# A change to a kernel

A Trainium2 kernel in Tile for eight cores. Each change is traced through the code before it is run; then its result is given, and at the end why.

## The inputs

From the reference program:

~~~python
kernel_name = 'mk_adaln_d1_jaxref_r8_dc4506'
_drawn_inputs = setup_float32
def setup_float32(seed: int=0):
    np.random.seed(seed)
    _w = jnp.asarray
    def _L0_attn_setup():
        import jax, jax.numpy as jnp
        import numpy as np
        HEADS = 16
        KV_HEADS = 4
        DIM_HEAD = 128
        DIM = 256
        ROPE_BASE = 10000.0
        def rotate_half(t):
            t1, t2 = jnp.split(t, 2, axis=-1)
            return jnp.concatenate((-t2, t1), axis=-1)
        def apply_rotary(t, cos, sin):
            return t * cos + rotate_half(t) * sin
        key = jax.random.key(0)
        ks = jax.random.split(key, 6)
        b, n = (4, 128)
        s = 1.0 / np.sqrt(DIM)
        x = jax.random.normal(ks[0], (b, n, DIM), dtype=jnp.float32)
        Wq = jax.random.normal(ks[1], (DIM, HEADS * DIM_HEAD), dtype=jnp.float32) * s
        Wk = jax.random.normal(ks[2], (DIM, KV_HEADS * DIM_HEAD), dtype=jnp.float32) * s
        Wv = jax.random.normal(ks[3], (DIM, KV_HEADS * DIM_HEAD), dtype=jnp.float32) * s
        Wo = jax.random.normal(ks[4], (HEADS * DIM_HEAD, DIM), dtype=jnp.float32) * s
        head_scale = 1.0 + 0.02 * jax.random.normal(ks[5], (1, HEADS, 1, 1), dtype=jnp.float32)
        return {'x': x, 'Wq': Wq, 'Wk': Wk, 'Wv': Wv, 'Wo': Wo, 'head_scale': head_scale}
    _L0_attn_in = _L0_attn_setup()
    def _L0_ffn_setup():
        import jax, jax.numpy as jnp
        import numpy as np
        TOP_K = 4
        key = jax.random.key(0)
        ks = jax.random.split(key, 5)
        H, I, E = (256, 96, 32)
        s = 0.02
        return {'hidden_states': jax.random.normal(ks[0], (1, 128, H), jnp.float32), 'router_w': jax.random.normal(ks[1], (E, H), jnp.float32) * s, 'gate_w': jax.random.normal(ks[2], (E, I, H), jnp.float32) * s, 'up_w': jax.random.normal(ks[3], (E, I, H), jnp.float32) * s, 'down_w': jax.random.normal(ks[4], (E, H, I), jnp.float32) * s}
    _L0_ffn_in = _L0_ffn_setup()
    _L0_c = _w((lambda *s: np.random.randn(*s).astype(np.float32) * 0.05)(4, 256))
    _L0_wmod = _w((lambda *s: np.random.randn(*s).astype(np.float32) * 0.05)(256, 6 * 256) * 256 ** (-0.5))
    _d = {'L0_attn_x': _L0_attn_in['x'], 'L0_attn_Wq': _L0_attn_in['Wq'], 'L0_attn_Wk': _L0_attn_in['Wk'], 'L0_attn_Wv': _L0_attn_in['Wv'], 'L0_attn_Wo': _L0_attn_in['Wo'], 'L0_attn_head_scale': _L0_attn_in['head_scale'], 'L0_ffn_router_w': _L0_ffn_in['router_w'], 'L0_ffn_gate_w': _L0_ffn_in['gate_w'], 'L0_ffn_up_w': _L0_ffn_in['up_w'], 'L0_ffn_down_w': _L0_ffn_in['down_w'], 'L0_c': _L0_c, 'L0_wmod': _L0_wmod}
    _x0 = _d['L0_attn_x']
    _d['L0_attn_x'] = jax.random.normal(jax.random.fold_in(jax.random.key(0), 1), (4, 1024, 256), dtype=_x0.dtype)
    del _x0
    return _d
def setup_float32(seed=0):
    import zlib
    import numpy as np
    out = dict(_drawn_inputs(seed))
    spreads = {}
    factors = {'L0_attn_head_scale': 8.0,
     'L0_ffn_router_w': 8.0,
     'L0_ffn_gate_w': 8.0,
     'L0_ffn_up_w': 8.0,
     'L0_ffn_down_w': 8.0}
    for name, (base, spread) in spreads.items():
        noise = np.random.default_rng([zlib.crc32(name.encode()), seed]).standard_normal(out[name].shape)
        drawn = base * np.exp(spread * noise) if base else spread * noise
        out[name] = jnp.asarray(drawn.astype(out[name].dtype))
    for name, factor in factors.items():
        out[name] = (out[name] * factor).astype(out[name].dtype)
    return out
def setup_inputs():
    return {k: jnp.asarray(v).astype(jnp.bfloat16) for k, v in setup_float32(0).items()}
~~~

## The kernel

This version passes the check below.

~~~python
import numpy as np
import ml_dtypes
import concourse.bass as bass
import concourse.tile as tile
from concourse import mybir
BF = mybir.dt.bfloat16
F32 = mybir.dt.float32
FH = mybir.dt.float16
ACTF = mybir.ActivationFunctionType
OP = mybir.AluOpType
GROUPS = [list(range(8))]
CORES = ("core_a", "core_b", "hbm")
def input_shard_spec():
    return {
        "L0_attn_x": (("core_a", "core_b"), None, None),
        "L0_c": (("core_a", "core_b"), None),
        "L0_ffn_gate_w": (CORES, None, None),
        "L0_ffn_up_w": (CORES, None, None),
        "L0_ffn_down_w": (CORES, None, None),
    }
def _consts():
    ident = np.eye(128, dtype=np.float32)
    k = np.arange(128)[:, None]
    q = np.arange(128)[None, :]
    tri = (k <= q).astype(np.float32)
    masks = np.stack([np.ones((128, 128), np.float32), tri, np.zeros((128, 128), np.float32)], axis=1)
    inv = 1.0 / 10000.0 ** (np.arange(0, 128, 2, dtype=np.float32) / 128.0)
    fr = np.arange(1024, dtype=np.float32)[None, :] * inv[:, None].astype(np.float32)
    cos = np.concatenate([np.cos(fr), np.cos(fr)], 0)
    sin = np.concatenate([np.sin(fr), -np.sin(fr)], 0)
    small = np.concatenate([ident, masks.reshape(128, 384)], 1)
    table = np.concatenate([ident, cos, sin], 1)
    return small.astype(ml_dtypes.bfloat16), table.astype(np.float16)
def kernel(tc, ins, outs):
    nc = tc.nc
    out = outs[0]
    x, c = ins["L0_attn_x"], ins["L0_c"]
    Wq, Wk, Wv, Wo = (ins["L0_attn_" + n] for n in ("Wq", "Wk", "Wv", "Wo"))
    hs, rw = ins["L0_attn_head_scale"], ins["L0_ffn_router_w"]
    gw, uw, dw, wmod = ins["L0_ffn_gate_w"], ins["L0_ffn_up_w"], ins["L0_ffn_down_w"], ins["L0_wmod"]
    V, S, P, T = nc.vector, nc.scalar, nc.gpsimd, nc.tensor
    small_np, table_np = _consts()
    small_d = nc.inline_tensor(small_np, name="small_consts")
    table_d = nc.inline_tensor(table_np, name="rope_table")
    half = V.partition_id() % 2
    from contextlib import ExitStack
    with ExitStack() as st:
        con = st.enter_context(tc.sbuf_pool(name="con", bufs=1))
        wk = st.enter_context(tc.sbuf_pool(name="wk", bufs=3))
        ps = st.enter_context(tc.psum_pool(name="ps", bufs=3))
        dr = st.enter_context(tc.tile_pool(name="dr", bufs=1, space=bass.MemoryType.DRAM))
        mhalf = con.tile([128, 8], F32, name="mhalf")
        P.memset(mhalf[:], -0.5)
        warm = con.tile([128, 1], F32, name="warm")
        P.memset(warm[:], 1.0)
        P.tensor_tensor(warm[:], warm[:], mhalf[:, 0:1], OP.pow)
        xs = con.tile([128, 8, 256], BF, name="xs")
        xv = x[0].rearrange("(t p) f -> p t f", p=128)
        nc.sync.dma_start(out=xs[:, 0:4], in_=xv[:, 0:4])
        cT = con.tile([128, 2], BF, name="cT")
        nc.scalar.dma_start(out=cT[:], in_=c[0].rearrange("(k p) -> p k", p=128), allow_slow_non_contiguous=True)
        nc.sync.dma_start(out=xs[:, 4:8], in_=xv[:, 4:8])
        setup = con.tile([128, 6144], BF, name="setup", tag="D")
        wm = setup[:, 0:3072].rearrange("p (k n) -> p k n", k=2)
        wmv = wmod[:, :].rearrange("(k p) n -> p k n", p=128)
        nc.scalar.dma_start(out=wm[:, :, 0:512], in_=wmv[:, :, 0:512])
        tab0 = con.tile([128, 2176], FH, name="tab0")
        ident = tab0[:, 0:128]
        tab = tab0[:, 128:2176].rearrange("p (a n) -> p a n", a=2)
        nc.sync.dma_start(out=tab0[:, 0:128], in_=table_d[:, 0:128])
        wks = con.tile([128, 2, 512], BF, name="wks")
        nc.sync.dma_start(out=wks[:], in_=Wk[:, :].rearrange("(k p) n -> p k n", p=128))
        wqs = con.tile([128, 2, 2048], BF, name="wqs", tag="A")
        wqv = Wq[:, :].rearrange("(k p) n -> p k n", p=128)
        nc.scalar.dma_start(out=wqs[:, :, 0:512], in_=wqv[:, :, 0:512])
        nc.sync.dma_start(out=tab0[:, 128:2176], in_=table_d[:, 128:2176])
        wvs = con.tile([128, 2, 512], BF, name="wvs")
        nc.scalar.dma_start(out=wvs[:], in_=Wv[:, :].rearrange("(k p) n -> p k n", p=128))
        sm = con.tile([128, 512], BF, name="sm")
        identb = sm[:, 0:128]
        nc.sync.dma_start(out=sm[:], in_=small_d[:, :])
        nc.sync.dma_start(out=wqs[:, :, 512:1024], in_=wqv[:, :, 512:1024])
        nc.sync.dma_start(out=wm[:, :, 512:1536], in_=wmv[:, :, 512:1536])
        gn = setup[:, 3072:3840].rearrange("p (t h) -> p t h", t=3)
        nc.sync.dma_start(out=gn, in_=gw[:, :, :].rearrange("e i h -> (e i) h").rearrange("(t p) h -> p t h", p=128))
        un = setup[:, 3840:4608].rearrange("p (t h) -> p t h", t=3)
        nc.sync.dma_start(out=un, in_=uw[:, :, :].rearrange("e i h -> (e i) h").rearrange("(t p) h -> p t h", p=128))
        dn = setup[:, 4608:5376].rearrange("p (k e i) -> p k e i", k=2, e=4)
        for k in range(2):
            nc.sync.dma_start(out=dn[:, k], in_=dw[:, k * 128:(k + 1) * 128, :].rearrange("e p i -> p e i"))
        nc.sync.dma_start(out=wqs[:, :, 1024:2048], in_=wqv[:, :, 1024:2048])
        wos = con.tile([128, 16, 256], BF, name="wos")
        nc.sync.dma_start(out=wos[:], in_=Wo[:, :].rearrange("(h p) n -> p h n", p=128))
        hsb = con.tile([128, 16], BF, name="hsb")
        nc.sync.dma_start(out=hsb[:], in_=hs[0].rearrange("h a b -> (a b) h").broadcast_to([128, 16]))
        rn = con.tile([32, 256], BF, name="rn")
        nc.sync.dma_start(out=rn[:], in_=rw[:, :])
        def ptile(shape, dt, tag):
            return ps.tile(shape, dt, tag=tag, name=tag, bufs={"s": 3, "po": 2, "m": 2, "y": 1}[tag])
        mv = con.tile([128, 8, 2], F32, name="mv")
        rstd = con.tile([128, 8], F32, name="rstd")
        ve = con.tile([128, 8], F32, name="ve")
        xn = con.tile([128, 8, 256], FH, name="xn", tag="E")
        def emit_ln(t0):
            for t in range(t0, t0 + 4):
                s6 = wk.tile([128, 6], F32, name="s6", bufs=4)
                V.bn_stats(s6[:], xs[:, t])
                V.bn_aggr(mv[:, t], s6[:])
            sl = slice(t0, t0 + 4)
            V.tensor_scalar(ve[:, sl], mv[:, sl, 1], 1e-5, None, OP.add)
            P.tensor_tensor(rstd[:, sl], ve[:, sl], mhalf[:, sl], OP.pow)
        def emit_xn(t0):
            for t in range(t0, t0 + 4):
                V.tensor_scalar(xn[:, t], xs[:, t], mv[:, t, 0:1], rstd[:, t:t + 1], OP.subtract, OP.mult)
        emit_ln(0)
        cf = con.tile([128, 2], F32, name="cf")
        S.activation(cf[:], cT[:], ACTF.Tanh, scale=0.5)
        sc0 = con.tile([128, 2], F32, name="sc0")
        V.scalar_tensor_tensor(sc0[:], cf[:], 1.0, cT[:], OP.add, OP.mult)
        scb = con.tile([128, 2], BF, name="scb")
        V.tensor_scalar(scb[:], sc0[:], 0.5, None, OP.mult)
        mods = con.tile([128, 4, 2], F32, name="mods")
        c1a = con.tile([128, 2, 2], F32, name="c1a")
        def emit_mod(a0):
            pm = ptile([128, 4], F32, "m")
            for a in range(2):
                off = (0, 256, 768, 1024)[a0 + a]
                for m in range(2):
                    for k in range(2):
                        T.matmul(pm[:, a * 2 + m:a * 2 + m + 1], wm[:, k, off + m * 128:off + (m + 1) * 128], scb[:, k:k + 1], start=(k == 0), stop=(k == 1))
            V.tensor_copy(mods[:, a0:a0 + 2].rearrange("p a b -> p (a b)"), pm[:])
            V.tensor_scalar(c1a[:, a0 // 2], mods[:, a0 + 1], 1.0, None, OP.add)
        gates = con.tile([128, 2, 256], F32, name="gates")
        def emit_gates():
            scB = con.tile([128, 2, 128], BF, name="scB")
            V.tensor_copy(scB[:], scb[:].unsqueeze(2).broadcast_to([128, 2, 128]))
            for a, off in enumerate((512, 1280)):
                pg = ptile([128, 256], F32, "m")
                for k in range(2):
                    T.matmul(pg[:], scB[:, k], wm[:, k, off:off + 256], start=(k == 0), stop=(k == 1))
                sg = wk.tile([128, 256], F32, name="sg", tag="f32t")
                V.tensor_scalar(sg[:], pg[:], 0.0, 2.0, OP.is_ge, OP.mult)
                mg = wk.tile([128, 256], F32, name="mg", tag="f32t")
                V.tensor_scalar(sg[:], sg[:], -1.0, None, OP.add)
                V.tensor_tensor(mg[:], pg[:], sg[:], OP.mult)
                V.scalar_tensor_tensor(gates[:, a], mg[:], 0.25, sg[:], OP.max, OP.mult)
        hT = con.tile([128, 2, 1024], FH, name="hT")
        def emit_hT(hf):
            for k in range(2):
                pt = ptile([128, 4, 128], FH, "m")
                for i in range(4):
                    T.transpose(pt[:, i], xn[:, hf * 4 + i, k * 128:(k + 1) * 128], ident)
                S.activation(hT[:, k, hf * 512:(hf + 1) * 512], pt[:].rearrange("p a b -> p (a b)"), ACTF.Identity, bias=mods[:, 0, k:k + 1], scale=c1a[:, 0, k:k + 1])
        emit_mod(0)
        emit_xn(0)
        emit_ln(4)
        emit_hT(0)
        emit_xn(4)
        emit_hT(1)
        hq = con.tile([128, 2, 512], FH, name="hq")
        for k in range(2):
            V.tensor_copy(hq[:, k].rearrange("p (j q) -> p j q", j=4), hT[:, k].rearrange("p (j h q) -> p j h q", j=4, h=2)[:, :, bass.ds(half, 1), :].rearrange("p j h q -> p j (h q)"))
        tabq = con.tile([128, 2, 512], FH, name="tabq")
        for k in range(2):
            V.tensor_copy(tabq[:, k].rearrange("p (j q) -> p j q", j=4), tab[:, k].rearrange("p (j h q) -> p j h q", j=4, h=2)[:, :, bass.ds(half, 1), :].rearrange("p j h q -> p j (h q)"))
        msk = con.tile([128, 2, 128], BF, name="msk")
        V.tensor_copy(msk[:], sm[:, 128:512].rearrange("p (a q) -> p a q", a=3)[:, bass.ds(1 - half, 2), :])
        xq = con.tile([128, 4, 256], BF, name="xq")
        V.tensor_copy(xq[:], xs[:].rearrange("p (j h) f -> p j h f", h=2)[:, :, bass.ds(half, 1), :].rearrange("p j h f -> p j (h f)"))
        V1 = con.tile([128, 8, 4, 129], BF, name="V1", tag="B")
        P.memset(V1[:, :, :, 128:129], 1.0)
        def emit_v(t):
            pv = ptile([128, 512], F32, "m")
            for k in range(2):
                T.matmul(pv[:], hT[:, k, t * 128:(t + 1) * 128], wvs[:, k], start=(k == 0), stop=(k == 1))
            S.copy(V1[:, t, :, 0:128], pv[:].rearrange("p (g d) -> p g d", g=4))
        def rope(dst, src_ps, cos, sin):
            qb = wk.tile([128, 512], FH, name="qb")
            S.copy(qb[:], src_ps[:])
            t1 = wk.tile([128, 512], FH, name="t1")
            t2 = wk.tile([128, 512], FH, name="t2")
            P.tensor_tensor(t1[:], qb[:], cos, OP.mult)
            V.tensor_tensor(t2[0:64], qb[64:128], sin[64:128], OP.mult)
            V.tensor_tensor(t2[64:128], qb[0:64], sin[0:64], OP.mult)
            V.tensor_tensor(dst, t1[:].rearrange("p (j q) -> p j q", j=4), t2[:].rearrange("p (j q) -> p j q", j=4), OP.add)
        kT = con.tile([128, 4, 1024], FH, name="kT")
        qT = con.tile([128, 4, 4, 4, 128], FH, name="qT", tag="C")
        def emit_k(g, hf):
            pk = ptile([128, 512], F32, "m")
            for k in range(2):
                T.matmul(pk[:], wks[:, k, g * 128:(g + 1) * 128], hT[:, k, hf * 512:(hf + 1) * 512], start=(k == 0), stop=(k == 1))
            rope(kT[:, g, hf * 512:(hf + 1) * 512].rearrange("p (j q) -> p j q", j=4), pk, tab[:, 0, hf * 512:(hf + 1) * 512], tab[:, 1, hf * 512:(hf + 1) * 512])
        def emit_q(g, r):
            h = g * 4 + r
            pq = ptile([128, 512], F32, "m")
            for k in range(2):
                T.matmul(pq[:], wqs[:, k, h * 128:(h + 1) * 128], hq[:, k], start=(k == 0), stop=(k == 1))
            rope(qT[:, g, :, r, :], pq, tabq[:, 0], tabq[:, 1])
        wloc = con.tile([128, 2304], BF, name="wloc", tag="F")
        WF = con.tile([128, 8, 2304], BF, name="WF")
        def emit_wprep():
            for a, src in enumerate((gn, un)):
                for k in range(2):
                    pt = ptile([128, 384], BF, "m")
                    for m in range(3):
                        T.transpose(pt[:, m * 128:(m + 1) * 128], src[:, m, k * 128:(k + 1) * 128], identb)
                    V.tensor_copy(wloc[:, a * 768 + k * 384:a * 768 + (k + 1) * 384], pt[:])
            for k in range(2):
                pt = ptile([128, 384], BF, "m")
                dv = dn[:, k].rearrange("p e i -> p (e i)")
                for m in range(3):
                    T.transpose(pt[:, m * 128:(m + 1) * 128], dv[:, m * 128:(m + 1) * 128], identb)
                V.tensor_copy(wloc[:, 1536:2304].rearrange("p (m n) -> p m n", m=3)[:, :, k * 128:(k + 1) * 128], pt[:].rearrange("p (m n) -> p m n", m=3))
            with tc.collective(replica_groups=GROUPS, shared_outs=[WF[:]], sems=1) as cc:
                (recv,) = cc.sems
                inc = cc.remote_dma_broadcast_einops(WF[:], wloc[:], remote_sem=recv, repeat="R p f -> S p R f")
                cc.wait_inc(recv, inc, acquire=[WF[:]])
        rT = con.tile([128, 2, 32], BF, name="rT")
        def emit_misc():
            pt = ptile([128, 2, 32], BF, "m")
            for k in range(2):
                T.transpose(pt[:, k], rn[:, k * 128:(k + 1) * 128], identb[0:32, 0:32])
            V.tensor_copy(rT[:], pt[:])
            P.tensor_tensor(wos[:], wos[:], hsb[:].unsqueeze(2).broadcast_to([128, 16, 256]), OP.mult)
        oTs = {}
        SCALE = float(1.0 / np.sqrt(128.0))
        rlb = con.tile([128, 64], F32, name="rlb")
        def emit_s(j, g):
            n = 2 * (j + 1)
            pT = wk.tile([128, 8, 512], BF, name="pT", bufs=2)
            for kt in [n - 2, n - 1] + list(range(n - 2)):
                s = ptile([128, 512], F32, "s")
                T.matmul(s[:], kT[:, g, kt * 128:(kt + 1) * 128], qT[:, g, j].rearrange("p r q -> p (r q)"), start=True, stop=True)
                S.activation(pT[:, kt], s[:], ACTF.Exp, scale=SCALE)
                if kt == n - 1:
                    pm_ = pT[:, n - 2:n].rearrange("p a (r q) -> p a r q", r=4)
                    (P if j >= 2 else V).tensor_tensor(pm_, pm_, msk[:].unsqueeze(2).broadcast_to([128, 2, 4, 128]), OP.mult)
            return pT
        def emit_pv(j, g, pT):
            n = 2 * (j + 1)
            if g == 0:
                oTs[j] = con.tile([128, 16, 128], FH, name="oT", bufs=2)
            on = wk.tile([128, 512], FH, name="on")
            for pr in range(2):
                po = ptile([128, 2, 129], F32, "po")
                for r in range(2):
                    rr = pr * 2 + r
                    for kt in range(n):
                        T.matmul(po[:, r], pT[:, kt, rr * 128:(rr + 1) * 128], V1[:, kt, g], start=(kt == 0), stop=(kt == n - 1))
                c0 = (j * 16) + g * 4 + pr * 2
                rl = rlb[:, c0:c0 + 2].unsqueeze(2)
                V.reciprocal(rl, po[:, :, 128:129])
                V.tensor_tensor(on[:, pr * 256:(pr + 1) * 256].rearrange("p (r d) -> p r d", r=2), po[:, :, 0:128], rl.broadcast_to([128, 2, 128]), OP.mult)
            pt = ptile([128, 4, 128], FH, "m")
            for r in range(4):
                T.transpose(pt[:, r], on[:, r * 128:(r + 1) * 128], ident)
            S.copy(oTs[j][:, g * 4:(g + 1) * 4, :], pt[:])
        x1 = con.tile([128, 4, 256], F32, name="x1")
        h2T = con.tile([128, 2, 4, 128], FH, name="h2T")
        wT = con.tile([32, 2, 256], BF, name="wT")
        def emit_post(j):
            pw = ptile([128, 256], F32, "m")
            for h in range(16):
                T.matmul(pw[:], oTs[j][:, h], wos[:, h], start=(h == 0), stop=(h == 15))
            ta = wk.tile([128, 256], F32, name="ta", tag="f32t")
            V.tensor_tensor(ta[:], pw[:], gates[:, 0], OP.mult)
            V.tensor_tensor(x1[:, j], ta[:], xq[:, j], OP.add)
            s6 = wk.tile([128, 6], F32, name="s6b")
            V.bn_stats(s6[:], x1[:, j])
            m2 = wk.tile([128, 2], F32, name="m2")
            V.bn_aggr(m2[:], s6[:])
            ve2 = wk.tile([128, 1], F32, name="ve2")
            V.tensor_scalar(ve2[:], m2[:, 1:2], 1e-5, None, OP.add)
            rs2 = wk.tile([128, 1], F32, name="rs2")
            P.tensor_tensor(rs2[:], ve2[:], mhalf[:, 0:1], OP.pow)
            xn2 = wk.tile([128, 256], FH, name="xn2")
            V.tensor_scalar(xn2[:], x1[:, j], m2[:, 0:1], rs2[:], OP.subtract, OP.mult)
            for k in range(2):
                pt = ptile([128, 128], FH, "m")
                T.transpose(pt[:], xn2[:, k * 128:(k + 1) * 128], ident)
                S.activation(h2T[:, k, j], pt[:], ACTF.Identity, bias=mods[:, 2, k:k + 1], scale=c1a[:, 1, k:k + 1])
            pr = ptile([128, 32], F32, "m")
            for k in range(2):
                T.matmul(pr[:], h2T[:, k, j], rT[:, k], start=(k == 0), stop=(k == 1))
            lg = wk.tile([128, 32], F32, name="lg")
            V.tensor_copy(lg[:], pr[:])
            t8 = wk.tile([128, 8], F32, name="t8")
            V.max(t8[:], lg[:])
            nm = wk.tile([128, 1], F32, name="nm")
            V.tensor_scalar(nm[:], t8[:, 0:1], -1.0, None, OP.mult)
            V.memset(t8[:, 4:8], -3.0e38)
            rep = wk.tile([128, 32], F32, name="rep")
            V.match_replace(rep[:], t8[:], lg[:], 3.0e38)
            ex = wk.tile([128, 32], F32, name="ex")
            S.activation(ex[:], lg[:], ACTF.Exp, bias=nm[:])
            V.tensor_tensor(rep[:], rep[:], lg[:], OP.not_equal)
            em = wk.tile([128, 32], F32, name="em")
            sm4 = wk.tile([128, 1], F32, name="sm4")
            V.scalar_tensor_tensor(em[:], ex[:], 0.5, rep[:], OP.mult, OP.mult, accum_out=sm4[:])
            rsm = wk.tile([128, 1], F32, name="rsm")
            V.reciprocal(rsm[:], sm4[:])
            wtok = wk.tile([128, 32], BF, name="wtok")
            V.tensor_scalar(wtok[:], em[:], rsm[:], 0.5, OP.mult, OP.mult)
            pt = ptile([32, 128], BF, "m")
            T.transpose(pt[:], wtok[:], identb)
            V.tensor_copy(wT[:, j // 2, (j % 2) * 128:(j % 2 + 1) * 128], pt[:])
        wBs = {}
        def emit_wb(pair, fresh=True):
            if fresh:
                wBs[pair] = con.tile([128, 24, 256], BF, name=f"wB{pair}", tag="DA"[pair])
            wB = wBs[pair]
            wd = dr.tile([32, 256], BF, name=f"wd{pair}")
            nc.sync.dma_start(out=wd[:], in_=wT[:, pair])
            wv = wB[:].rearrange("p (a m) n -> p a m n", m=3)
            sv = wd[:].rearrange("(a e) n -> e a n", e=4)
            pieces = [(0, 0, 96, 0), (0, 96, 32, 1), (1, 0, 64, 1), (1, 64, 64, 2), (2, 0, 32, 2), (2, 32, 96, 3)]
            for i, (m, p0, np_, e) in enumerate(pieces):
                src = sv[e:e + 1].broadcast_to([np_, 8, 256])
                nc.sync.dma_start(out=wv[p0:p0 + np_, :, m, :], in_=src)
        NPRE = 2
        hpre = [con.tile([128, 2, 256], BF, name=f"hpre{i}") for i in range(NPRE)]
        obs = [con.tile([128, 2, 256], BF, name=f"ob{p}") for p in range(2)]
        NI = 12
        def emit_gu(pair, i):
            G = ptile([128, 2, 256], F32, "s")
            U = ptile([128, 2, 256], F32, "po")
            for dst, base in ((G, 0), (U, 768)):
                for z in range(2):
                    r, m = divmod(2 * i + z, 3)
                    for k in range(2):
                        o = base + k * 384 + m * 128
                        T.matmul(dst[:, z], WF[:, r, o:o + 128], h2T[:, k, 2 * pair:2 * pair + 2].rearrange("p j q -> p (j q)"), start=(k == 0), stop=(k == 1))
            th = wk.tile([128, 2, 256], BF, name="th")
            S.activation(th[:], G[:], ACTF.Tanh, scale=0.5)
            av = wk.tile([128, 2, 256], BF, name="av")
            V.scalar_tensor_tensor(av[:], th[:], 1.0, G[:], OP.add, OP.mult)
            uv = wk.tile([128, 2, 256], BF, name="uv")
            V.tensor_tensor(uv[:], U[:], av[:], OP.mult)
            hv = hpre[i] if pair == 1 and i < NPRE else wk.tile([128, 2, 256], BF, name="hv")
            P.tensor_tensor(hv[:], uv[:], wBs[pair][:, 2 * i:2 * i + 2], OP.mult)
            return hv
        def emit_down(y, i, hv):
            for z in range(2):
                r, m = divmod(2 * i + z, 3)
                for tt in range(2):
                    T.matmul(y[:, tt], hv[:, z, tt * 128:(tt + 1) * 128], WF[:, r, 1536 + m * 256:1536 + (m + 1) * 256], start=(i == 0 and z == 0 and tt == 0), stop=(i == NI - 1 and z == 1), skip_group_check=True)
        def emit_ffn(pair, skip=0, lag=1, between=lambda i: None):
            y = ptile([128, 2, 256], F32, "y")
            hvs = list(hpre[:skip])
            for i in range(NI + lag):
                if skip <= i < NI:
                    hvs.append(emit_gu(pair, i))
                if i >= lag:
                    emit_down(y, i - lag, hvs[i - lag])
                between(i)
            ob = obs[pair]
            for tt in range(2):
                ty = wk.tile([128, 256], F32, name="ty", tag="f32t")
                V.tensor_tensor(ty[:], y[:, tt], gates[:, 1], OP.mult)
                V.tensor_tensor(ob[:, tt], ty[:], x1[:, 2 * pair + tt], OP.add)
        def emit_send(pair):
            ob = obs[pair]
            ev = con.tile([128, 8, 512], BF, name=f"ev{pair}", tag="BC"[pair])
            with tc.collective(replica_groups=GROUPS, shared_outs=[ev[:]], sems=1) as cc:
                (recv,) = cc.sems
                inc = cc.remote_dma_broadcast_einops(ev[:], ob[:].rearrange("p a b -> p (a b)"), remote_sem=recv, repeat="R p f -> S p R f")
                cc.wait_inc(recv, inc, acquire=[ev[:]])
            ov = out[:, :, :].rearrange("b (w j h p) f -> w b p h j f", w=2, j=2, h=2, p=128)
            evv = ev[:].rearrange("p (b h) (j f) -> b p h j f", h=2, j=2)
            for b in range(4):
                for h in range(2):
                    (nc.sync if h == 0 else nc.scalar).dma_start(out=ov[pair, b][:, h], in_=evv[b][:, h])
        def emit_check():
            ok = wk.tile([128, 64], F32, name="ok")
            cnt = wk.tile([128, 1], F32, name="cnt")
            V.tensor_scalar(ok[:], rlb[:], 1e20, None, OP.is_lt)
            V.scalar_tensor_tensor(ok[:], rlb[:], 1e-25, ok[:], OP.is_gt, OP.mult, accum_out=cnt[:])
            ones = wk.tile([128, 1], F32, name="ones")
            V.memset(ones[:], 1.0)
            pc = ptile([1, 1], F32, "m")
            T.matmul(pc[:], cnt[:], ones[:], start=True, stop=True)
            flag = con.tile([1, 1], mybir.dt.int32, name="flag")
            V.tensor_scalar(flag[:], pc[:], -1.0, 8192.0, OP.mult, OP.add)
            return nc.values_load(flag[0:1, 0:1], min_val=0, max_val=8192)
        def emit_exact():
            mq = wk.tile([128, 2, 128], F32, name="mq", bufs=1)
            for a in range(2):
                pt = ptile([128, 128], BF, "m")
                T.transpose(pt[:], msk[:, a], identb)
                V.tensor_scalar(mq[:, a], pt[:], -1.0, 1e30, OP.add, OP.mult)
            ss = con.tile([128, 1024], F32, name="ss", tag="E")
            pq = con.tile([128, 1024], BF, name="pq", tag="F")
            for j in range(4):
                n = 2 * (j + 1)
                for g in range(4):
                    pT = wk.tile([128, 8, 512], BF, name="pT", bufs=2)
                    for r in range(4):
                        for c0 in range(0, n, 4):
                            w = min(4, n - c0) * 128
                            s_ = ptile([128, 512], F32, "s")
                            T.matmul(s_[:, 0:w], qT[:, g, j, r], kT[:, g, c0 * 128:c0 * 128 + w], start=True, stop=True)
                            V.tensor_copy(ss[:, c0 * 128:c0 * 128 + w], s_[:, 0:w])
                        mt = ss[:, (n - 2) * 128:n * 128]
                        V.tensor_tensor(mt, mt, mq[:].rearrange("p a q -> p (a q)"), OP.add)
                        nm = wk.tile([128, 1], F32, name="nmx")
                        V.tensor_reduce(nm[:], ss[:, 0:n * 128], mybir.AxisListType.X, OP.max)
                        V.tensor_scalar(nm[:], nm[:], -SCALE, None, OP.mult)
                        S.activation(pq[:, 0:n * 128], ss[:, 0:n * 128], ACTF.Exp, bias=nm[:], scale=SCALE)
                        for c0 in range(0, n, 4):
                            w = min(4, n - c0)
                            pt = ptile([128, 4, 128], BF, "m")
                            for i in range(w):
                                T.transpose(pt[:, i], pq[:, (c0 + i) * 128:(c0 + i + 1) * 128], identb)
                            V.tensor_copy(pT[:, c0:c0 + w, r * 128:(r + 1) * 128], pt[:, 0:w])
                    emit_pv(j, g, pT)
                emit_post(j)
            emit_wb(0, fresh=False)
            emit_ffn(0)
            emit_wb(1, fresh=False)
            for i in range(NPRE):
                emit_gu(1, i)
        emit_k(0, 0)
        emit_q(0, 0)
        emit_k(0, 1)
        for r in range(1, 4):
            emit_q(0, r)
        for t in range(4):
            emit_v(t)
        pend = []
        def flush():
            for a in pend:
                emit_pv(*a)
                if a[1] == 3:
                    emit_post(a[0])
            pend.clear()
        def att(j, g):
            pT = emit_s(j, g)
            flush()
            pend.append((j, g, pT))
        extra = {0: emit_wprep, 1: emit_gates, 2: lambda: emit_mod(2), 3: emit_misc}
        for g in range(4):
            if g:
                emit_k(g, 0)
                for r in range(4):
                    emit_q(g, r)
                emit_k(g, 1)
            att(0, g)
            extra[g]()
            att(1, g)
            if g == 0:
                for t in range(4, 8):
                    emit_v(t)
        att(2, 0)
        emit_wb(0)
        for g in range(1, 4):
            att(2, g)
        for g in range(4):
            att(3, g)
        flush()
        bad = emit_check()
        emit_wb(1)
        emit_ffn(0)
        for i in range(NPRE):
            emit_gu(1, i)
        with tc.If(bad != 0, preferred_fallthrough_block=False):
            emit_exact()
        emit_send(0)
        emit_ffn(1, NPRE)
        emit_send(1)
~~~

## The check

Each version is built for the chip and then run in the instruction-level simulator with its race detector on. The run must end, and the outputs must be finite and agree with the reference within bounds. A version can fail by a data race, a semaphore race, a deadlock, NaN or inf, wrong values, a read of memory that it has not written, or a refusal by the build. The simulator fills memory that was never written with NaN and refuses most reads of bytes that still belong to an earlier tile. Tile gives a tile its slot at its first write; tiles of one tag take their slots in the order in which the code first writes them, while other ready work may be reordered; a deadlock over slots is found when the kernel is built. The race detector takes semaphore waits and drains, with what follows from them, as order. Queue order serves between TensorE's matmuls and transposes, except in the row-tile case below; on another engine it does not order a compute instruction's write after an earlier compute instruction's read, whatever the distance. It also counts as data races, when nothing orders them, two engines on one PSUM bank and 32-partition quadrant, reads included; two matmuls from different row tiles of one tiling mode into one bank and quadrant; and two Pool instructions in which different Q7 cores both read or both write the same 16 partitions, the cores being counted from each operand's start partition. A wait on an engine's compute instruction covers its earlier compute instructions. Most reads of SBUF or PSUM bytes last written under another tensor's name are refused, padding included.

## Change 1, to the kernel above

~~~diff
--- before.py
+++ after.py
@@ -54,47 +54,50 @@
         warm = con.tile([128, 1], F32, name="warm")
         P.memset(warm[:], 1.0)
         P.tensor_tensor(warm[:], warm[:], mhalf[:, 0:1], OP.pow)
+        dum = con.tile([128, 1], F32, name="dum")
+        S.activation(dum[:], mhalf[:, 0:1], ACTF.Tanh)
         xs = con.tile([128, 8, 256], BF, name="xs")
         xv = x[0].rearrange("(t p) f -> p t f", p=128)
-        nc.sync.dma_start(out=xs[:, 0:4], in_=xv[:, 0:4])
+        tab0 = con.tile([128, 2176], FH, name="tab0")
+        ident = tab0[:, 0:128]
+        tab = tab0[:, 128:2176].rearrange("p (a n) -> p a n", a=2)
         cT = con.tile([128, 2], BF, name="cT")
-        nc.scalar.dma_start(out=cT[:], in_=c[0].rearrange("(k p) -> p k", p=128), allow_slow_non_contiguous=True)
-        nc.sync.dma_start(out=xs[:, 4:8], in_=xv[:, 4:8])
         setup = con.tile([128, 6144], BF, name="setup", tag="D")
         wm = setup[:, 0:3072].rearrange("p (k n) -> p k n", k=2)
         wmv = wmod[:, :].rearrange("(k p) n -> p k n", p=128)
-        nc.scalar.dma_start(out=wm[:, :, 0:512], in_=wmv[:, :, 0:512])
-        tab0 = con.tile([128, 2176], FH, name="tab0")
-        ident = tab0[:, 0:128]
-        tab = tab0[:, 128:2176].rearrange("p (a n) -> p a n", a=2)
-        nc.sync.dma_start(out=tab0[:, 0:128], in_=table_d[:, 0:128])
         wks = con.tile([128, 2, 512], BF, name="wks")
-        nc.sync.dma_start(out=wks[:], in_=Wk[:, :].rearrange("(k p) n -> p k n", p=128))
         wqs = con.tile([128, 2, 2048], BF, name="wqs", tag="A")
         wqv = Wq[:, :].rearrange("(k p) n -> p k n", p=128)
-        nc.scalar.dma_start(out=wqs[:, :, 0:512], in_=wqv[:, :, 0:512])
-        nc.sync.dma_start(out=tab0[:, 128:2176], in_=table_d[:, 128:2176])
         wvs = con.tile([128, 2, 512], BF, name="wvs")
-        nc.scalar.dma_start(out=wvs[:], in_=Wv[:, :].rearrange("(k p) n -> p k n", p=128))
         sm = con.tile([128, 512], BF, name="sm")
         identb = sm[:, 0:128]
-        nc.sync.dma_start(out=sm[:], in_=small_d[:, :])
-        nc.sync.dma_start(out=wqs[:, :, 512:1024], in_=wqv[:, :, 512:1024])
-        nc.sync.dma_start(out=wm[:, :, 512:1536], in_=wmv[:, :, 512:1536])
+        ld = nc.sync.dma_start
+        ld(out=xs[:, 0:4], in_=xv[:, 0:4])
+        ld(out=cT[:], in_=c[0].rearrange("(k p) -> p k", p=128), allow_slow_non_contiguous=True)
+        ld(out=xs[:, 4:8], in_=xv[:, 4:8])
+        ld(out=wm[:, :, 0:512], in_=wmv[:, :, 0:512])
+        ld(out=tab0[:, 0:128], in_=table_d[:, 0:128])
+        ld(out=wks[:], in_=Wk[:, :].rearrange("(k p) n -> p k n", p=128))
+        ld(out=wqs[:, :, 0:512], in_=wqv[:, :, 0:512])
+        ld(out=tab0[:, 128:2176], in_=table_d[:, 128:2176])
+        ld(out=wvs[:], in_=Wv[:, :].rearrange("(k p) n -> p k n", p=128))
+        ld(out=sm[:], in_=small_d[:, :])
+        ld(out=wqs[:, :, 512:1024], in_=wqv[:, :, 512:1024])
+        ld(out=wqs[:, :, 1024:2048], in_=wqv[:, :, 1024:2048])
+        ld(out=wm[:, :, 512:1536], in_=wmv[:, :, 512:1536])
         gn = setup[:, 3072:3840].rearrange("p (t h) -> p t h", t=3)
-        nc.sync.dma_start(out=gn, in_=gw[:, :, :].rearrange("e i h -> (e i) h").rearrange("(t p) h -> p t h", p=128))
+        ld(out=gn, in_=gw[:, :, :].rearrange("e i h -> (e i) h").rearrange("(t p) h -> p t h", p=128))
         un = setup[:, 3840:4608].rearrange("p (t h) -> p t h", t=3)
-        nc.sync.dma_start(out=un, in_=uw[:, :, :].rearrange("e i h -> (e i) h").rearrange("(t p) h -> p t h", p=128))
+        ld(out=un, in_=uw[:, :, :].rearrange("e i h -> (e i) h").rearrange("(t p) h -> p t h", p=128))
         dn = setup[:, 4608:5376].rearrange("p (k e i) -> p k e i", k=2, e=4)
         for k in range(2):
-            nc.sync.dma_start(out=dn[:, k], in_=dw[:, k * 128:(k + 1) * 128, :].rearrange("e p i -> p e i"))
-        nc.sync.dma_start(out=wqs[:, :, 1024:2048], in_=wqv[:, :, 1024:2048])
+            ld(out=dn[:, k], in_=dw[:, k * 128:(k + 1) * 128, :].rearrange("e p i -> p e i"))
         wos = con.tile([128, 16, 256], BF, name="wos")
-        nc.sync.dma_start(out=wos[:], in_=Wo[:, :].rearrange("(h p) n -> p h n", p=128))
+        ld(out=wos[:], in_=Wo[:, :].rearrange("(h p) n -> p h n", p=128))
         hsb = con.tile([128, 16], BF, name="hsb")
-        nc.sync.dma_start(out=hsb[:], in_=hs[0].rearrange("h a b -> (a b) h").broadcast_to([128, 16]))
+        ld(out=hsb[:], in_=hs[0].rearrange("h a b -> (a b) h").broadcast_to([128, 16]))
         rn = con.tile([32, 256], BF, name="rn")
-        nc.sync.dma_start(out=rn[:], in_=rw[:, :])
+        ld(out=rn[:], in_=rw[:, :])
         def ptile(shape, dt, tag):
             return ps.tile(shape, dt, tag=tag, name=tag, bufs={"s": 3, "po": 2, "m": 2, "y": 1}[tag])
         mv = con.tile([128, 8, 2], F32, name="mv")
@@ -111,7 +114,8 @@
             P.tensor_tensor(rstd[:, sl], ve[:, sl], mhalf[:, sl], OP.pow)
         def emit_xn(t0):
             for t in range(t0, t0 + 4):
-                V.tensor_scalar(xn[:, t], xs[:, t], mv[:, t, 0:1], rstd[:, t:t + 1], OP.subtract, OP.mult)
+                last = V.tensor_scalar(xn[:, t], xs[:, t], mv[:, t, 0:1], rstd[:, t:t + 1], OP.subtract, OP.mult)
+            return last
         emit_ln(0)
         cf = con.tile([128, 2], F32, name="cf")
         S.activation(cf[:], cT[:], ACTF.Tanh, scale=0.5)
@@ -150,23 +154,27 @@
                 pt = ptile([128, 4, 128], FH, "m")
                 for i in range(4):
                     T.transpose(pt[:, i], xn[:, hf * 4 + i, k * 128:(k + 1) * 128], ident)
-                S.activation(hT[:, k, hf * 512:(hf + 1) * 512], pt[:].rearrange("p a b -> p (a b)"), ACTF.Identity, bias=mods[:, 0, k:k + 1], scale=c1a[:, 0, k:k + 1])
+                if k == 0:
+                    S.activation(hT[:, k, hf * 512:(hf + 1) * 512], pt[:].rearrange("p a b -> p (a b)"), ACTF.Identity, bias=mods[:, 0, k:k + 1], scale=c1a[:, 0, k:k + 1])
+                else:
+                    V.tensor_scalar(hT[:, k, hf * 512:(hf + 1) * 512], pt[:].rearrange("p a b -> p (a b)"), c1a[:, 0, k:k + 1], mods[:, 0, k:k + 1], OP.mult, OP.add)
         emit_mod(0)
+        emit_ln(4)
         emit_xn(0)
-        emit_ln(4)
         emit_hT(0)
-        emit_xn(4)
+        lastx = emit_xn(4)
         emit_hT(1)
         hq = con.tile([128, 2, 512], FH, name="hq")
         for k in range(2):
             V.tensor_copy(hq[:, k].rearrange("p (j q) -> p j q", j=4), hT[:, k].rearrange("p (j h q) -> p j h q", j=4, h=2)[:, :, bass.ds(half, 1), :].rearrange("p j h q -> p j (h q)"))
         tabq = con.tile([128, 2, 512], FH, name="tabq")
-        for k in range(2):
-            V.tensor_copy(tabq[:, k].rearrange("p (j q) -> p j q", j=4), tab[:, k].rearrange("p (j h q) -> p j h q", j=4, h=2)[:, :, bass.ds(half, 1), :].rearrange("p j h q -> p j (h q)"))
         msk = con.tile([128, 2, 128], BF, name="msk")
-        V.tensor_copy(msk[:], sm[:, 128:512].rearrange("p (a q) -> p a q", a=3)[:, bass.ds(1 - half, 2), :])
         xq = con.tile([128, 4, 256], BF, name="xq")
-        V.tensor_copy(xq[:], xs[:].rearrange("p (j h) f -> p j h f", h=2)[:, :, bass.ds(half, 1), :].rearrange("p j h f -> p j (h f)"))
+        with tc.issue_after(lastx.ins):
+            for k in range(2):
+                V.tensor_copy(tabq[:, k].rearrange("p (j q) -> p j q", j=4), tab[:, k].rearrange("p (j h q) -> p j h q", j=4, h=2)[:, :, bass.ds(half, 1), :].rearrange("p j h q -> p j (h q)"))
+            V.tensor_copy(msk[:], sm[:, 128:512].rearrange("p (a q) -> p a q", a=3)[:, bass.ds(1 - half, 2), :])
+            V.tensor_copy(xq[:], xs[:].rearrange("p (j h) f -> p j h f", h=2)[:, :, bass.ds(half, 1), :].rearrange("p j h f -> p j (h f)"))
         V1 = con.tile([128, 8, 4, 129], BF, name="V1", tag="B")
         P.memset(V1[:, :, :, 128:129], 1.0)
         def emit_v(t):
@@ -221,7 +229,9 @@
             for k in range(2):
                 T.transpose(pt[:, k], rn[:, k * 128:(k + 1) * 128], identb[0:32, 0:32])
             V.tensor_copy(rT[:], pt[:])
-            P.tensor_tensor(wos[:], wos[:], hsb[:].unsqueeze(2).broadcast_to([128, 16, 256]), OP.mult)
+            for q in range(4):
+                sl = slice(q * 4, q * 4 + 4)
+                V.tensor_tensor(wos[:, sl], wos[:, sl], hsb[:, sl].unsqueeze(2).broadcast_to([128, 4, 256]), OP.mult)
         oTs = {}
         SCALE = float(1.0 / np.sqrt(128.0))
         rlb = con.tile([128, 64], F32, name="rlb")
@@ -239,7 +249,7 @@
         def emit_pv(j, g, pT):
             n = 2 * (j + 1)
             if g == 0:
-                oTs[j] = con.tile([128, 16, 128], FH, name="oT", bufs=2)
+                oTs[j] = con.tile([128, 16, 128], FH, name="oT", bufs=3)
             on = wk.tile([128, 512], FH, name="on")
             for pr in range(2):
                 po = ptile([128, 2, 129], F32, "po")
@@ -257,7 +267,7 @@
             S.copy(oTs[j][:, g * 4:(g + 1) * 4, :], pt[:])
         x1 = con.tile([128, 4, 256], F32, name="x1")
         h2T = con.tile([128, 2, 4, 128], FH, name="h2T")
-        wT = con.tile([32, 2, 256], BF, name="wT")
+        wT = con.tile([32, 512], BF, name="wT")
         def emit_post(j):
             pw = ptile([128, 256], F32, "m")
             for h in range(16):
@@ -303,73 +313,94 @@
             V.tensor_scalar(wtok[:], em[:], rsm[:], 0.5, OP.mult, OP.mult)
             pt = ptile([32, 128], BF, "m")
             T.transpose(pt[:], wtok[:], identb)
-            V.tensor_copy(wT[:, j // 2, (j % 2) * 128:(j % 2 + 1) * 128], pt[:])
-        wBs = {}
-        def emit_wb(pair, fresh=True):
-            if fresh:
-                wBs[pair] = con.tile([128, 24, 256], BF, name=f"wB{pair}", tag="DA"[pair])
-            wB = wBs[pair]
-            wd = dr.tile([32, 256], BF, name=f"wd{pair}")
-            nc.sync.dma_start(out=wd[:], in_=wT[:, pair])
-            wv = wB[:].rearrange("p (a m) n -> p a m n", m=3)
+            V.tensor_copy(wT[:, j * 128:(j + 1) * 128], pt[:])
+        GRP = ((0, 1), (2,), (3,))
+        wB0 = None
+        wBs, evs, obs, NT, Z, NI = [], [], [], [], [], []
+        for sl in GRP:
+            NT.append(128 * len(sl))
+            Z.append(512 // NT[-1])
+            NI.append(24 // Z[-1])
+        def alloc_wb():
+            a = con.tile([128, 24, 256], BF, name="wBa", tag="D")
+            b = con.tile([128, 2, 24, 128], BF, name="wBb", tag="A")
+            wBs.extend([a[:], b[:, 0], b[:, 1]])
+        def emit_wb(u):
+            nt = NT[u]
+            t0 = GRP[u][0] * 128
+            wd = dr.tile([32, nt], BF, name=f"wd{u}")
+            nc.sync.dma_start(out=wd[:], in_=wT[:, t0:t0 + nt])
+            wv = wBs[u].rearrange("p (a m) n -> p a m n", m=3)
             sv = wd[:].rearrange("(a e) n -> e a n", e=4)
             pieces = [(0, 0, 96, 0), (0, 96, 32, 1), (1, 0, 64, 1), (1, 64, 64, 2), (2, 0, 32, 2), (2, 32, 96, 3)]
             for i, (m, p0, np_, e) in enumerate(pieces):
-                src = sv[e:e + 1].broadcast_to([np_, 8, 256])
+                src = sv[e:e + 1].broadcast_to([np_, 8, nt])
                 nc.sync.dma_start(out=wv[p0:p0 + np_, :, m, :], in_=src)
-        NPRE = 2
-        hpre = [con.tile([128, 2, 256], BF, name=f"hpre{i}") for i in range(NPRE)]
-        obs = [con.tile([128, 2, 256], BF, name=f"ob{p}") for p in range(2)]
-        NI = 12
-        def emit_gu(pair, i):
-            G = ptile([128, 2, 256], F32, "s")
-            U = ptile([128, 2, 256], F32, "po")
-            for dst, base in ((G, 0), (U, 768)):
-                for z in range(2):
-                    r, m = divmod(2 * i + z, 3)
+        for u in range(3):
+            obs.append(con.tile([128, NT[u] // 128, 256], BF, name=f"ob{u}"))
+        def emit_gu(u, i, GU=None):
+            z_, nt = Z[u], NT[u]
+            if GU is None:
+                GU = ptile([128, z_, nt], F32, "s"), ptile([128, z_, nt], F32, "po")
+            j0 = GRP[u][0]
+            for dst, base in zip(GU, (0, 768)):
+                for z in range(z_):
+                    r, m = divmod(z_ * i + z, 3)
                     for k in range(2):
                         o = base + k * 384 + m * 128
-                        T.matmul(dst[:, z], WF[:, r, o:o + 128], h2T[:, k, 2 * pair:2 * pair + 2].rearrange("p j q -> p (j q)"), start=(k == 0), stop=(k == 1))
-            th = wk.tile([128, 2, 256], BF, name="th")
+                        T.matmul(dst[:, z], WF[:, r, o:o + 128], h2T[:, k, j0:j0 + nt // 128].rearrange("p j q -> p (j q)"), start=(k == 0), stop=(k == 1))
+            return GU
+        def emit_act(u, i, GU):
+            z_, nt = Z[u], NT[u]
+            G, U = GU
+            th = wk.tile([128, z_, nt], BF, name="th")
             S.activation(th[:], G[:], ACTF.Tanh, scale=0.5)
-            av = wk.tile([128, 2, 256], BF, name="av")
+            av = wk.tile([128, z_, nt], BF, name="av")
             V.scalar_tensor_tensor(av[:], th[:], 1.0, G[:], OP.add, OP.mult)
-            uv = wk.tile([128, 2, 256], BF, name="uv")
+            uv = wk.tile([128, z_, nt], BF, name="uv")
             V.tensor_tensor(uv[:], U[:], av[:], OP.mult)
-            hv = hpre[i] if pair == 1 and i < NPRE else wk.tile([128, 2, 256], BF, name="hv")
-            P.tensor_tensor(hv[:], uv[:], wBs[pair][:, 2 * i:2 * i + 2], OP.mult)
+            hv = wk.tile([128, z_, nt], BF, name="hv")
+            P.tensor_tensor(hv[:], uv[:], wBs[u][:, z_ * i:z_ * (i + 1)], OP.mult)
             return hv
-        def emit_down(y, i, hv):
-            for z in range(2):
-                r, m = divmod(2 * i + z, 3)
-                for tt in range(2):
-                    T.matmul(y[:, tt], hv[:, z, tt * 128:(tt + 1) * 128], WF[:, r, 1536 + m * 256:1536 + (m + 1) * 256], start=(i == 0 and z == 0 and tt == 0), stop=(i == NI - 1 and z == 1), skip_group_check=True)
-        def emit_ffn(pair, skip=0, lag=1, between=lambda i: None):
-            y = ptile([128, 2, 256], F32, "y")
-            hvs = list(hpre[:skip])
-            for i in range(NI + lag):
-                if skip <= i < NI:
-                    hvs.append(emit_gu(pair, i))
-                if i >= lag:
-                    emit_down(y, i - lag, hvs[i - lag])
-                between(i)
-            ob = obs[pair]
-            for tt in range(2):
+        def emit_down(u, y, i, hv):
+            z_ = Z[u]
+            for z in range(z_):
+                r, m = divmod(z_ * i + z, 3)
+                for tt in range(NT[u] // 128):
+                    T.matmul(y[:, tt], hv[:, z, tt * 128:(tt + 1) * 128], WF[:, r, 1536 + m * 256:1536 + (m + 1) * 256], start=(i == 0 and z == 0 and tt == 0), stop=(i == NI[u] - 1 and z == z_ - 1), skip_group_check=True)
+        def emit_ffn(u, y, GU=None, end=lambda: None):
+            if GU is None:
+                GU = emit_gu(u, 0)
+            hv = emit_act(u, 0, GU)
+            for i in range(1, NI[u]):
+                h2 = emit_act(u, i, emit_gu(u, i))
+                emit_down(u, y, i - 1, hv)
+                hv = h2
+            end()
+            emit_down(u, y, NI[u] - 1, hv)
+        def new_y(u):
+            return ptile([128, NT[u] // 128, 256], F32, "m" if u else "y")
+        def emit_send(u, y):
+            ob = obs[u]
+            n = NT[u] // 128
+            for tt in range(n):
                 ty = wk.tile([128, 256], F32, name="ty", tag="f32t")
                 V.tensor_tensor(ty[:], y[:, tt], gates[:, 1], OP.mult)
-                V.tensor_tensor(ob[:, tt], ty[:], x1[:, 2 * pair + tt], OP.add)
-        def emit_send(pair):
-            ob = obs[pair]
-            ev = con.tile([128, 8, 512], BF, name=f"ev{pair}", tag="BC"[pair])
-            with tc.collective(replica_groups=GROUPS, shared_outs=[ev[:]], sems=1) as cc:
+                V.tensor_tensor(ob[:, tt], ty[:], x1[:, GRP[u][0] + tt], OP.add)
+            ev = evs[u]
+            with tc.collective(replica_groups=GROUPS, shared_outs=[ev], sems=1) as cc:
                 (recv,) = cc.sems
-                inc = cc.remote_dma_broadcast_einops(ev[:], ob[:].rearrange("p a b -> p (a b)"), remote_sem=recv, repeat="R p f -> S p R f")
-                cc.wait_inc(recv, inc, acquire=[ev[:]])
-            ov = out[:, :, :].rearrange("b (w j h p) f -> w b p h j f", w=2, j=2, h=2, p=128)
-            evv = ev[:].rearrange("p (b h) (j f) -> b p h j f", h=2, j=2)
-            for b in range(4):
-                for h in range(2):
-                    (nc.sync if h == 0 else nc.scalar).dma_start(out=ov[pair, b][:, h], in_=evv[b][:, h])
+                inc = cc.remote_dma_broadcast_einops(ev, ob[:].rearrange("p a b -> p (a b)"), remote_sem=recv, repeat="R p f -> S p R f")
+                cc.wait_inc(recv, inc, acquire=[ev])
+            ov = out[:, :, :].rearrange("b (j h p) f -> p h b j f", j=4, h=2, p=128)
+            evv = ev.rearrange("p (b h) (j f) -> p h b j f", h=2, j=n)
+            for h in range(2):
+                j0 = GRP[u][0]
+                if n == 1:
+                    (nc.sync, nc.scalar)[h].dma_start(out=ov[:, h, :, j0], in_=evv[:, h, :, 0])
+                else:
+                    for jj in range(n):
+                        (nc.sync, nc.scalar)[h].dma_start(out=ov[:, h, :, j0 + jj], in_=evv[:, h, :, jj])
         def emit_check():
             ok = wk.tile([128, 64], F32, name="ok")
             cnt = wk.tile([128, 1], F32, name="cnt")
@@ -414,18 +445,11 @@
                             V.tensor_copy(pT[:, c0:c0 + w, r * 128:(r + 1) * 128], pt[:, 0:w])
                     emit_pv(j, g, pT)
                 emit_post(j)
-            emit_wb(0, fresh=False)
-            emit_ffn(0)
-            emit_wb(1, fresh=False)
-            for i in range(NPRE):
-                emit_gu(1, i)
-        emit_k(0, 0)
-        emit_q(0, 0)
-        emit_k(0, 1)
-        for r in range(1, 4):
-            emit_q(0, r)
-        for t in range(4):
-            emit_v(t)
+            emit_wb(0)
+            emit_ffn(0, y0)
+            emit_wb(1)
+            emit_wb(2)
+            emit_gu(1, 0, GU1)
         pend = []
         def flush():
             for a in pend:
@@ -437,33 +461,54 @@
             pT = emit_s(j, g)
             flush()
             pend.append((j, g, pT))
-        extra = {0: emit_wprep, 1: emit_gates, 2: lambda: emit_mod(2), 3: emit_misc}
+        emit_k(0, 0)
+        emit_q(0, 0)
+        for r in range(1, 4):
+            emit_q(0, r)
+        for t in range(2):
+            emit_v(t)
+        emit_k(0, 1)
+        for t in range(2, 6):
+            emit_v(t)
+        extra = {0: emit_wprep, 1: emit_gates, 2: lambda: (emit_mod(2), emit_misc()), 3: lambda: None}
         for g in range(4):
-            if g:
-                emit_k(g, 0)
-                for r in range(4):
-                    emit_q(g, r)
-                emit_k(g, 1)
             att(0, g)
-            extra[g]()
+            if g < 3:
+                emit_k(g + 1, 0)
+                emit_q(g + 1, 0)
+                emit_q(g + 1, 1)
             att(1, g)
             if g == 0:
-                for t in range(4, 8):
-                    emit_v(t)
-        att(2, 0)
+                emit_v(6)
+                emit_v(7)
+            extra[g]()
+            if g < 3:
+                emit_q(g + 1, 2)
+                emit_q(g + 1, 3)
+            att(2, g)
+            if g < 3:
+                emit_k(g + 1, 1)
+        att(3, 0)
+        alloc_wb()
         emit_wb(0)
         for g in range(1, 4):
-            att(2, g)
-        for g in range(4):
             att(3, g)
         flush()
         bad = emit_check()
         emit_wb(1)
-        emit_ffn(0)
-        for i in range(NPRE):
-            emit_gu(1, i)
+        emit_wb(2)
+        y0 = new_y(0)
+        GU1 = []
+        emit_ffn(0, y0, end=lambda: GU1.extend(emit_gu(1, 0)))
         with tc.If(bad != 0, preferred_fallthrough_block=False):
             emit_exact()
-        emit_send(0)
-        emit_ffn(1, NPRE)
-        emit_send(1)
+        ev0 = con.tile([128, 8, 512], BF, name="ev0", tag="B")
+        ev1 = con.tile([128, 2, 8, 256], BF, name="ev1", tag="C")
+        evs.extend([ev0[:], ev1[:, 0], ev1[:, 1]])
+        y1, y2 = new_y(1), new_y(2)
+        emit_send(0, y0)
+        emit_ffn(1, y1, GU1)
+        GU2 = emit_gu(2, 0)
+        emit_send(1, y1)
+        emit_ffn(2, y2, GU2)
+        emit_send(2, y2)
~~~

### Trace

1. Hunks, in order.
 - Prologue: new `dum` [128,1] F32; every load moves to `nc.sync`; the second half of `wqs` loads earlier.
 - `emit_xn` returns its last instruction. In `emit_hT`, k=1 goes to VectorE. `emit_ln(4)` precedes `emit_xn(0)`. The copies into `tabq`, `msk`, `xq` sit in `tc.issue_after(lastx.ins)`.
 - `wos` scaling moves from Pool to VectorE in four slices.
 - `oT` bufs go 2 to 3; `wT` becomes [32,512].
 - FFN: groups (0,1),(2),(3); `wBa` tag D, `wBb` tag A; `hpre` gone; three `ob` tiles; y0 in tag y, y1 and y2 in tag m; three sends into `ev0` (tag B) and the halves of `ev1` (tag C).
 - `emit_exact` rewrites `y0` and `GU1`; the main schedule is reordered.

2. Loads. Are any bytes read unloaded? `wqs` 0:512, 512:1024 and 1024:2048 are all loaded; `wm` 0:512 and 512:1536 likewise; `tab0` in two pieces; `sm`, `wks`, `wvs`, `wos`, `hsb`, `rn` whole. `dum` reads `mhalf`, which `P.memset(mhalf[:], -0.5)` wrote, and nothing reads `dum`. Closed.

3. VectorE form in `emit_hT`. The input is PSUM fp16, the output SBUF fp16, and the two pointer scalars `c1a` and `mods` are both F32. The Trainium skill lets VectorE read PSUM at any dtype and requires two pointer scalars to share a dtype; both hold. The value `pt*c1a + mods` equals the Identity activation. With k=0 on ScalarE and k=1 on VectorE the `pt` tiles are separate, so separate banks. Closed.

4. `issue_after`. Could its edges form a cycle? The edges go from four later VectorE copies to the last `emit_xn(4)` instruction, which depends on `xs`, `mv`, `rstd` and the xn slot, none of which depends on `tabq`, `msk` or `xq`. No cycle. The attribute `.ins` is builder behaviour not printed.

5. `wos` slices: q=0 gives heads 0:4, q=3 gives 12:16. `hsb[:, sl].unsqueeze(2)` broadcasts to [128,4,256]. Both inputs start at partition 0, so the quadrant hazard is absent. `emit_misc` is traced at g=2, before `emit_post(0)`. Closed.

6. Attention order. Before the loop: `emit_k(0,0)`, q 0..3, v 0,1, `emit_k(0,1)`, v 2..5. At g=0, att(0,0) reads kT blocks 0,1. att(1,0) flushes pv(0,0), which needs V1 0,1. att(2,0) reads kT blocks 0..5 and flushes pv(1,0), needing V1 0..3. v 6,7 come after att(1,0). For g=1, k half 0 and all four q are traced before att(0,1), and k half 1 follows att(2,0). pv(2,0), flushed in att(0,1), needs V1 0..5. At g=3, att(1,3) flushes (0,3) and runs `emit_post(0)`; att(2,3) runs post(1); att(3,0) runs post(2). `emit_gates` (g=1) and `emit_mod(2)` with `emit_misc` (g=2) precede them. Every producer comes first.

7. Do `oT` slots deadlock? oT0, oT1, oT2 are first written by pv(0,0), pv(1,0) and pv(2,0) and fill three slots. oT3 is first written by pv(3,0), flushed in att(3,1), after post(0) in trace order, and post(0) needs nothing from oT3. Two bufs would have cycled; three do not. `pT` has at most two live, matching its two bufs.

8. `emit_wb`. `emit_wb(0)` comes after att(3,0), so `wT[:, 0:256]` from posts 0 and 1 is written. u=1 reads 256:384 and u=2 reads 384:512, both after the final `flush()`. Six pieces cover 128 partitions for m=0 (96+32), m=1 (64+64), m=2 (32+96), with all eight `a`. Slot D: `setup` was last read by `emit_mod(2)`, `emit_gates` and `emit_wprep`. Slot A: `wqs` was last read by `emit_q(3,3)`. `wBb` takes 2*24*128*2 = 12288 bytes, the size tag A already had. Closed.

9. FFN indices. NT = 256,128,128; Z = 2,4,4; NI = 12,6,6. For u=1, i=0 gives 0..3; i=3 gives 12..15, r=4,m=0 to r=5,m=0; i=5 gives 20..23, ending at r=7,m=2. `h2T` blocks are 0:2, 2:3, 3:4. G and U are 4*128*4 = 2048 bytes, one bank. Each z sends `start` at k=0 and accumulates at k=1 before the next z clears bits, so finished columns keep their data. For y0 only the first matmul starts; tt=1 finds clear bits and overwrites. The values hold.

10. PSUM slots: 3+2+2+1 = 8 banks. GU1 is written before the If and read after it, holding one `s` and one `po` slot. Inside `emit_exact`, two `s` and one `po` remain. `emit_pv` drains `po` before needing another; `emit_gu(0,i+1)` waits on `uv(i)`, which needs only G, U and th of i. No cycle. `emit_gu(1, 0, GU1)` rewrites the same tiles after the exact h2T, and `y0` is rewritten with a fresh start. After the If, y1 and y2 take the two `m` slots and no further `m` tile is written. `hv` and `h2` are two live in three slots.

11. Sends. `ob` tiles are separate. `ev0` (B) follows V1's last read and `ev1` (C) qT's last, both in `emit_exact` at the latest. Could the second half of `ev1` be filled by a peer before qT is done? The slot is taken at the first collective on `ev1`, itself after the If; each half has its own collective with its own acquire. The ready-signal code is not printed. The halves are disjoint and contiguous per partition. Output rows are (j h p): the reader takes rank 2b+h and block j0+jj, giving j=0,1, then 2, then 3; every row is written once.

12. SBUF, since the total is near the limit. con: xs 4096, D 12288, tab0 4352, wks and wvs 4096, A 12288, sm 1024, wos 8192, rn 512, E 4096, gates 2048, scB 512, hT 4096, hq, tabq and xq 6144, msk 512, B 8256, kT 8192, C 16384, F 4608, WF 36864, rT and rlb 384, oT 12288, x1 4096, h2T 2048, wT 1024, obs 2048: 160448. Small tiles at 32 bytes add 480: 160928. wk: f32t 3072, qb/t1/t2 9216, pT 16384, on 3072, xn2 1536, lg/rep/ex/em 1536, wtok 192, th/av/uv/hv 12288, ok 768, mq 1024: 49088, plus 1184 small: 50272. Total 211200, against 208 KiB = 212992, which the Trainium skill's SBUF page gives as about the usable size. It fits by about 1,600 bytes; the earlier kernel stood at about 209120.

13. Forecast. No step found a fault. The riskiest new access is the GU1 pair held in PSUM across the If, closed by `emit_gu(1, 0, GU1)` rewriting the same tiles and by the one `po` slot sufficing inside. What remains uncertain is the margin of about 1,600 bytes and the collective on half a tile. A pass is expected.

Verdict before the run: it passes the check (chance of passing: 81 in 100).

### Result

The version passed the check.

## Why change 1 passed

A near version read memory that it had not written, or went out of bounds:

~~~text
concourse.bass_interp.WorkerFailure: Worker process crashed during simulation: 1 (exit code 1), 2 (exit code 1), 3 (exit code 1), 4 (exit code 1), 6 (exit code 1), 7 (exit code 1), 8 (exit code 1)
Worker 1 raised RuntimeError: Attempt to read data for sbuf tensor rT_246 (id: 48) accessed memory that's uninitialized
(The other workers' errors are in this exception's `raised`, and on stderr.)
~~~

From that version to this one:

~~~diff
--- before.py
+++ after.py
@@ -471,5 +471,5 @@
         for t in range(2, 6):
             emit_v(t)
-        extra = {0: emit_wprep, 1: emit_gates, 2: lambda: emit_mod(2), 3: emit_misc}
+        extra = {0: emit_wprep, 1: emit_gates, 2: lambda: (emit_mod(2), emit_misc()), 3: lambda: None}
         for g in range(4):
             att(0, g)
~~~

`emit_post` reads `rT` in `T.matmul(pr[:], h2T[:, k, j], rT[:, k], ...)`; only `V.tensor_copy(rT[:], pt[:])` in `emit_misc` writes it. `flush()` runs `emit_post(0)` when (0,3) is pending, so first inside `att(1, 3)`. The new loop calls `extra[g]()` after `att(1, g)`. The line `2: lambda: (emit_mod(2), emit_misc())` therefore traces `emit_misc` at g=2, ahead of `att(0, 3)` and `att(1, 3)`.

The near version's `3: emit_misc` put the write after `att(1, 3)`, hence after `emit_post(0)`. Its message, uninitialized `rT_246`, names that read. The rule comes from code and message: Tile tracks accesses as traced, so an earlier-traced read gets no dependency on a later-traced write.

The same late `emit_misc` would also have let post 0 multiply by the unscaled `wos`: finite, loaded data, so wrong values rather than this message (no outputs were compared, since the run stopped at `rT`).

The original kernel also had `3: emit_misc`, but there `extra[g]()` stood between `att(0, g)` and `att(1, g)`, so it came before the flush that runs post 0. Moving the call after `att(1, g)` removed that protection, and moving `emit_misc` to g=2 restored it.

On a chip. No chip run of this version is shown, and a pass in the simulator leaves that open.

The trace in hindsight. The forecast was right. Step 5 ("`emit_misc` is traced at g=2, before `emit_post(0)`") and step 6, which placed post 0 in `att(1,3)`, decided it, though step 5 spoke of the `wos` scaling and neither named `rT`. The step 12 sums recount to 211200 bytes, about 1,600 under the about 212,800 usable; the build accepted it. Steps 4 and 11 rested on unprinted builder code, `.ins` and the ready signals; the pass settles both for the simulator only.

To carry over. When a hook that prepares shared tiles moves past a call that may flush deferred work, find which flush first reads each tile the hook writes, and check that the write is still traced before it.
